# A change to a kernel

A Trainium2 kernel in Tile. Each change is traced through the code before it is run; then its result is given, and at the end why.

## The inputs

From the reference program:

~~~python
kernel_name = 'mk_decoder_preln_d1_seqx_r8_d90bc3'
~~~

The reference program's inputs, by name, type and shape:

~~~text
x: float32 [64, 64, 128]
ctx_1024: float32 [64, 64, 128]
L0_attn_W_DQ: float32 [128, 32]
L0_attn_b_DQ: float32 [32]
L0_attn_W_UQ: float32 [32, 1024]
L0_attn_b_UQ: float32 [1024]
L0_attn_W_DKV: float32 [128, 32]
L0_attn_b_DKV: float32 [32]
L0_attn_W_UK: float32 [32, 1024]
L0_attn_b_UK: float32 [1024]
L0_attn_W_UV: float32 [32, 1024]
L0_attn_b_UV: float32 [1024]
L0_attn_W_QR: float32 [32, 256]
L0_attn_b_QR: float32 [256]
L0_attn_W_KR: float32 [128, 32]
L0_attn_b_KR: float32 [32]
L0_attn_W_O: float32 [1024, 128]
L0_attn_b_O: float32 [128]
L0_xattn_Wg: float32 [128, 8]
L0_xattn_bg: float32 [8]
L0_xattn_W1: float32 [8, 128, 512]
L0_xattn_b1: float32 [8, 512]
L0_xattn_W2: float32 [8, 512, 128]
L0_xattn_b2: float32 [8, 128]
L0_ffn_gate_w: float32 [32, 128]
L0_ffn_gate_bias: float32 [32]
L0_ffn_w_gate: float32 [32, 64, 128]
L0_ffn_w_up: float32 [32, 64, 128]
L0_ffn_w_down: float32 [32, 128, 64]
L0_ffn_sh_gate: float32 [128, 128]
L0_ffn_sh_up: float32 [128, 128]
L0_ffn_sh_down: float32 [128, 128]
~~~

## The kernel

This version passes the check below.

~~~python
import math
from contextlib import ExitStack
import concourse.bass as bass
import concourse.tile as tile
from concourse import mybir
from concourse.masks import make_identity
from concourse._compat import with_exitstack
F32 = mybir.dt.float32
F32R = mybir.dt.float32r
BF16 = mybir.dt.bfloat16
I32 = mybir.dt.int32
U32 = mybir.dt.uint32
DRAM = bass.MemoryType.DRAM
AF = mybir.ActivationFunctionType
ALU = mybir.AluOpType
AX = mybir.AxisListType
PSUM = bass.MemoryType.PSUM
P = 128
D = 128
B, S = 64, 64
TOK = B * S
TB = 512
NBLK = TOK // TB
NB = TB // S
NT = TB // P
NTT = TOK // P
H = 8
NQ = H // 2
DC = 32
DK = DC + 1
KA = DC + 2 * DK
HG = 3
NG = (H + HG - 1) // HG
EX = 8
TOPK = 2
XT = 512
XC = XT // P
NX = (TOPK * TOK + EX * (XT - 1)) // XT
FC = 4
ER = 32
NCH = ER // 2
GR = 8
EPS = 1e-5
NEVER = -3.0e38
@with_exitstack
def decoder_kernel(ctx: ExitStack, tc: tile.TileContext, a: dict, out: bass.AP):
    nc = tc.nc
    wp = ctx.enter_context(tc.tile_pool(name="weights", bufs=1))
    sm = ctx.enter_context(tc.tile_pool(name="small", bufs=1))
    dram = ctx.enter_context(tc.tile_pool(name="dram", bufs=1, space=DRAM))
    def load(pool, name, shape, src=None, eng=None):
        t = pool.tile(shape, F32, tag=name, name=name)
        (eng or nc.sync).dma_start(out=t, in_=a[name] if src is None else src)
        return t
    def in_tiles(ap, blk):
        return ap[blk * TB : (blk + 1) * TB, :].rearrange("(n p) d -> p n d", p=P)
    xs = wp.tile([P, NTT, D], F32, tag="xs", name="xs")
    def xblk(blk):
        return xs[:, blk * NT : (blk + 1) * NT, :]
    nc.sync.dma_start(out=xblk(0), in_=in_tiles(a["x"], 0))
    ident = wp.tile([P, P], F32, tag="ident", name="ident")
    make_identity(nc, ident)
    neg_half = wp.tile([P, NT], F32, tag="neg_half", name="neg_half")
    nc.gpsimd.memset(neg_half, -0.5)
    def per_row(ap, shape):
        return ap.unsqueeze(ap.ndim).to_broadcast(shape)
    def pair(pool, name, shape):
        return [pool.tile(shape, F32R, tag=name + x, name=name + x) for x in "hl"]
    def split(hi, lo, src, hi_eng=None, lo_eng=None):
        if hi_eng is nc.vector:
            nc.vector.tensor_copy(hi, src)
        else:
            nc.scalar.copy(hi, src)
        (lo_eng or nc.vector).tensor_tensor(lo, src, hi, ALU.subtract)
    def mm3(out, w, x, start, stop):
        nc.tensor.matmul(out, lhsT=w[0], rhs=x[0], start=start, stop=False)
        nc.tensor.matmul(out, lhsT=w[0], rhs=x[1], start=False, stop=False)
        nc.tensor.matmul(out, lhsT=w[1], rhs=x[0], start=False, stop=stop)
    def moments(x):
        nt = x.shape[1]
        stats = sm.tile([P, NT, 6], F32, tag="stats", name="stats", bufs=2)
        mv = sm.tile([P, NT, 2], F32, tag="mv", name="mv", bufs=3)
        for n in range(nt):
            nc.vector.bn_stats(stats[:, n, :], x[:, n, :])
            nc.vector.bn_aggr(mv[:, n, :], stats[:, n, :])
        ve = sm.tile([P, NT], F32, tag="ve", name="ve", bufs=2)
        nc.vector.tensor_scalar(ve[:, 0:nt], mv[:, 0:nt, 1], EPS, None, ALU.add)
        rstd = sm.tile([P, NT], F32, tag="rstd", name="rstd", bufs=3)
        nc.gpsimd.tensor_tensor(rstd[:, 0:nt], ve[:, 0:nt], neg_half[:, 0:nt], ALU.pow)
        return mv, rstd
    def scaled(x, mv, rstd, pool, tag, bufs):
        xn = pool.tile([P, x.shape[1], D], F32, tag=tag, name=tag, bufs=bufs)
        for n in range(x.shape[1]):
            nc.vector.tensor_scalar(xn[:, n, :], x[:, n, :], mv[:, n, 0:1], rstd[:, n : n + 1], ALU.subtract, ALU.mult)
        return xn
    def scaled_act(x, mv, rstd, pool, tag, bufs):
        n = x.shape[1]
        off = sm.tile([P, NT], F32, tag="off", name="off", bufs=2)
        nc.vector.scalar_tensor_tensor(off[:, 0:n], mv[:, 0:n, 0], -1.0, rstd[:, 0:n], ALU.mult, ALU.mult)
        xn = pool.tile([P, n, D], F32, tag=tag, name=tag, bufs=bufs)
        for i in range(n):
            nc.scalar.activation(
                xn[:, i, :], x[:, i, :], AF.Identity, bias=off[:, i : i + 1], scale=rstd[:, i : i + 1]
            )
        return xn
    def transposed(src, ps, tag, cols=NT):
        pt = ps.tile([D, cols * P], F32, tag=tag, name="pt")
        for n in range(cols):
            nc.tensor.transpose(pt[:, n * P : (n + 1) * P], src[:, n, :], ident)
        return pt
    def transposed_back(yT, ps, tag, cols=NT):
        pt = ps.tile([P, cols, D], F32, tag=tag, name="pt")
        for n in range(cols):
            nc.tensor.transpose(pt[:, n, :], yT[:, n * P : (n + 1) * P], ident)
        return pt
    def drain(g):
        for _ in g:
            pass
    def together(main, n_main, side, n_side):
        done = 0
        for i, _ in enumerate(main):
            while side is not None and done < (i + 1) * n_side / n_main:
                if next(side, "end") == "end":
                    side = None
                done += 1
        if side is not None:
            drain(side)
    slots = dram.tile([NX * XT, D], F32, tag="slots", name="slots")
    results = dram.tile([NX * XT, D], F32, tag="results", name="results")
    xw = dram.tile([EX, P, 4, FC * P], F32, tag="xw", name="xw")
    slot = [wp.tile([P, NTT], U32, tag=f"slot{k}", name=f"slot{k}") for k in range(TOPK)]
    weight = [wp.tile([P, NTT], F32, tag=f"weight{k}", name=f"weight{k}") for k in range(TOPK)]
    expert = wp.tile([P, NX], I32, tag="expert", name="expert")
    tri = wp.tile([P, EX * EX], F32, tag="tri", name="tri")
    ctx_a = ExitStack()
    wa = ctx_a.enter_context(tc.tile_pool(name="attn_w", bufs=1))
    aa = ctx_a.enter_context(tc.tile_pool(name="attn_a", bufs=2))
    ps = ctx_a.enter_context(tc.tile_pool(name="ps_attn", bufs=2, space=PSUM))
    rt = ctx_a.enter_context(tc.tile_pool(name="route", bufs=1))
    ctx_p = ExitStack()
    prep = ctx_p.enter_context(tc.tile_pool(name="prep", bufs=1))
    w_in = load(wa, "w_in", [P, KA + P + 3])
    w_cq, w_z = w_in[:, 0:KA], w_in[:, KA : KA + P]
    b_cq, b_z, b_v = (w_in[:, KA + P + i : KA + P + i + 1] for i in range(3))
    w_qk = load(prep, "w_qk", [P, H * (KA + DC + 1)])
    w_uq = w_qk[:, 0 : H * KA].rearrange("p (h c) -> p h c", c=KA)
    w_uk = w_qk[:, H * KA : H * (KA + DC)].rearrange("p (h c) -> p h c", c=DC)
    b_uk = w_qk[:, H * (KA + DC) :]
    m = prep.tile([P, H, KA], F32, tag="m_f", name="m_f")
    for r in (DC, 3 * DC):
        nc.sync.dma_start(out=m[r : r + DC], in_=a["w_qr"])
    nc.sync.dma_start(out=xblk(1), in_=in_tiles(a["x"], 1))
    own = load(prep, "own", [HG * DK, HG])
    w_vo = load(prep, "w_vo", [P, H * (S + D + 1)])
    w_uv = w_vo[:, 0 : H * S].rearrange("p (h c) -> p h c", c=S)
    w_o = w_vo[:, H * S : H * (S + D)].rearrange("p (h c) -> p h c", c=D)
    b_uv = w_vo[:, H * (S + D) :]
    b_o = load(prep, "b_o", [1, D])
    m_hl = pair(wa, "m", [P, H, DK])
    ms_hl = pair(prep, "ms", [P, H, KA])
    vo = wa.tile([S + 1, NQ, D], F32, tag="vo", name="vo")
    b_k = wa.tile([HG * DK, NG], F32, tag="b_k", name="b_k")
    bs_k = prep.tile([KA, H], F32, tag="bs_k", name="bs_k")
    def groups():
        return [(g, HG * g, min(HG, H - HG * g)) for g in range(NG)]
    def prepare_keys():
        for i in range(2):
            hs = slice(i * H // 2, (i + 1) * H // 2)
            pm = ps.tile([DC, H // 2, KA], F32, tag="a", name="pm")
            for h in range(H // 2):
                g = i * H // 2 + h
                nc.tensor.matmul(pm[:, h, :], lhsT=w_uk[:, g, :], rhs=w_uq[:, g, :], start=True, stop=True)
            nc.vector.tensor_copy(m[0:DC, hs], pm)
            nc.scalar.copy(m[2 * DC : 3 * DC, hs], pm)
        split(*ms_hl, m)
        pb = ps.tile([KA, H], F32, tag="d", name="pbs")
        for h in range(H):
            nc.tensor.matmul(pb[:, h : h + 1], lhsT=w_uq[:, h, :], rhs=b_uk[:, h : h + 1], start=True, stop=True)
        nc.vector.tensor_copy(bs_k, pb)
    def prepare_more_keys():
        once = slice(DC, DC + DK)
        for t, ts in zip(m_hl, ms_hl):
            nc.gpsimd.tensor_copy(t, ts[:, :, once])
        w1q = prep.tile([P, H, DK], F32, tag="w1q", name="w1q")
        nc.gpsimd.tensor_copy(w1q, w_uq[:, :, once])
        pb = ps.tile([HG * DK, NG, HG], F32, tag="d", name="pb")
        for g, h, n in groups():
            nc.tensor.matmul(
                pb[0 : n * DK, g, 0:n], lhsT=w1q[:, h : h + n, :].rearrange("p h c -> p (h c)"),
                rhs=b_uk[:, h : h + n], start=True, stop=True,
            )
        for g, h, n in groups():
            t = prep.tile([HG * DK, HG], F32, tag="b_own", name="b_own", bufs=NG)
            nc.vector.tensor_tensor(t[0 : n * DK, 0:n], pb[0 : n * DK, g, 0:n], own[0 : n * DK, 0:n], ALU.mult)
            nc.vector.tensor_reduce(b_k[0 : n * DK, g : g + 1], t[0 : n * DK, 0:n], AX.X, ALU.add)
    def prepare_values():
        pv = ps.tile([S, NQ, D], F32, tag="a", name="pv")
        for q in range(NQ):
            for j in range(2):
                h = 2 * q + j
                nc.tensor.matmul(pv[:, q, :], lhsT=w_uv[:, h, :], rhs=w_o[:, h, :], start=j == 0, stop=j == 1)
        nc.scalar.copy(vo[0:S], pv)
        pb = ps.tile([1, D], F32, tag="d", name="pbx")
        for h in range(H):
            nc.tensor.matmul(pb, lhsT=b_uv[:, h : h + 1], rhs=w_o[:, h, :], start=h == 0, stop=False)
        for q in range(NQ):
            nc.tensor.matmul(pb, lhsT=b_v[0:S], rhs=vo[0:S, q, :], start=False, stop=q == NQ - 1)
        nc.vector.tensor_tensor(vo[S : S + 1, 0, :], pb, b_o, ALU.add)
    UB = 2
    units = [[0], [1]] + [[b, b + 1] for b in range(2, NBLK, UB)]
    cq2, zb2 = [], []
    kz2 = [wa.tile([KA, H, UB * NB, S], F32R, tag="kz0", name="kz0")]
    for k in range(2):
        cq2.append(wa.tile([KA, UB * NB, 2, S], F32R, tag=f"cq{k}", name=f"cq{k}"))
        zb2.append(wa.tile([P, UB * NB, 2, DC], F32, tag=f"zb{k}", name=f"zb{k}"))
    def blank(k, eng):
        eng.memset(cq2[k].bitcast(F32)[:, :, 1, :], 0.0)
        eng.memset(zb2[k], 0.0)
    az3 = [wa.tile([S + 1, NQ, P], F32, tag=f"az{k}", name=f"az{k}") for k in range(3)]
    def place(blk):
        return (0 if blk < 2 else blk // UB % 2), blk % UB * NB
    def keys(unit):
        n = len(unit)
        k, s0 = place(unit[0])
        cq, zb = cq2[k], zb2[k]
        xT = aa.tile([D, UB, TB], F32, tag="xT", name="xT", bufs=1)
        z = aa.tile([P, UB, TB], F32R, tag="z", name="z", bufs=1)
        for i, blk in enumerate(unit):
            x = xblk(blk)
            mv, rstd = moments(x)
            yield
            xn = scaled_act(x, mv, rstd, aa, "xn", 1)
            pt = transposed(xn, ps, "a")
            nc.scalar.copy(xT[:, i], pt)
            yield
            seqs = slice(s0 + i * NB, s0 + (i + 1) * NB)
            pq = ps.tile([KA, NB, S], F32, tag="a", name="pq")
            nc.tensor.matmul(pq.rearrange("p b t -> p (b t)"), lhsT=w_cq, rhs=xT[:, i], start=True, stop=True)
            nc.scalar.activation(cq[:, seqs, 0, :], pq, AF.Identity, bias=b_cq[0:KA])
            nc.vector.scalar_tensor_tensor(
                cq[0:DC, seqs, 0, :], pq[0:DC], b_cq[0:DC], cq[0:DC, seqs, 0, :], ALU.add, ALU.subtract
            )
            pz = ps.tile([P, TB], F32, tag="a", name="pz")
            nc.tensor.matmul(pz, lhsT=w_z, rhs=xT[:, i], start=True, stop=True)
            nc.scalar.activation(z[:, i], pz, AF.Identity, bias=b_z)
            nc.vector.scalar_tensor_tensor(z[S:P, i], pz[S:P], b_z[S:P], z[S:P, i], ALU.add, ALU.subtract)
            yield
            pv = ps.tile([P, NT, DC], F32, tag="d", name="pv")
            for t in range(NT):
                nc.tensor.matmul(
                    pv[:, t, :], lhsT=xT[:, i, t * P : (t + 1) * P], rhs=w_z[:, 0:DC], start=True, stop=True
                )
            for o in range(2):
                for j in range(2):
                    nc.scalar.copy(
                        zb[j * S : (j + 1) * S, s0 + i * NB + o : s0 + (i + 1) * NB : 2, j, :], pv[o * S : (o + 1) * S]
                    )
            yield
        if n == 1:
            kz = kz2[k]
            for h in range(H):
                pk = ps.tile([KA, NB, S], F32, tag="a", name="pks")
                o = pk.rearrange("p b t -> p (b t)")
                nc.tensor.matmul(o, lhsT=ms_hl[0][:, h, :], rhs=z[:, 0], start=True, stop=False)
                nc.tensor.matmul(o, lhsT=ms_hl[1][0:S, h, :], rhs=z[0:S, 0], start=False, stop=True)
                t = kz[:, h, s0 : s0 + NB, :]
                nc.scalar.activation(t, pk, AF.Identity, bias=bs_k[:, h : h + 1])
                r = slice(2 * DC, KA - 1)
                nc.vector.scalar_tensor_tensor(t[r], pk[r], bs_k[r, h : h + 1], t[r], ALU.add, ALU.subtract)
                if h % 2:
                    yield
            return
        kz = kz2[k]
        for g, h0, hn in groups():
            rows = hn * DK
            kk = [aa.tile([HG * DK, UB, TB], F32R, tag=f"kk{x}", name=f"kk{x}", bufs=3) for x in "hl"]
            for i in range(n):
                pk = ps.tile([HG * DK, TB], F32, tag="a", name="pk")
                w = [t[:, h0 : h0 + hn, :].rearrange("p h c -> p (h c)") for t in m_hl]
                nc.tensor.matmul(pk[0:rows], lhsT=w[0], rhs=z[:, i], start=True, stop=False)
                nc.tensor.matmul(pk[0:rows], lhsT=w[1][0:S], rhs=z[0:S, i], start=False, stop=True)
                b = b_k[0:rows, g : g + 1]
                nc.scalar.activation(kk[0][0:rows, i], pk[0:rows], AF.Identity, bias=b)
                nc.vector.scalar_tensor_tensor(
                    kk[1][0:rows, i], pk[0:rows], b, kk[0][0:rows, i], ALU.add, ALU.subtract
                )
                if i < n - 1:
                    yield
            seqs = slice(s0, s0 + n * NB)
            for j in range(hn):
                for r0, width, src in ((0, DC, kk[0]), (DC, DK, kk[0]), (DC + DK, DK, kk[1])):
                    nc.sync.dma_start(
                        out=kz[r0 : r0 + width, h0 + j, seqs, :].rearrange("c b t -> c (b t)").bitcast(F32),
                        in_=src[j * DK : j * DK + width, 0:n].rearrange("c i t -> c (i t)").bitcast(F32),
                    )
            yield
    scale = 1.0 / math.sqrt(D + DC)
    prs, ats, atTs, x_mv, xns = {}, {}, {}, {}, {}
    def scores(t):
        k, s0 = place(t // NT)
        s0 += t % NT * 2
        prs[t] = ps.tile([P, H, S], F32, tag="b", name="pr")
        for i in range(2):
            nc.tensor.matmul(
                prs[t], lhsT=cq2[k].rearrange("p b k t -> p (b k t)")[:, (2 * s0 + i) * S : (2 * s0 + i + 2) * S],
                rhs=kz2[k][:, :, s0 + i, :], start=i == 0, stop=i == 1,
            )
    def relative(t):
        shape = [P, H, S]
        pr = prs.pop(t)
        mx = sm.tile([P, H], F32, tag="amx", name="amx", bufs=2)
        nc.vector.tensor_reduce(mx, pr, AX.X, ALU.max)
        ats[t] = aa.tile(shape, F32, tag="at", name="at", bufs=4)
        nc.vector.tensor_tensor(ats[t], pr, per_row(mx, shape), ALU.subtract)
    def exponent(t):
        nc.scalar.activation(ats[t], ats[t], AF.Exp, scale=scale)
    def weighted(t):
        den = sm.tile([P, H], F32, tag="aden", name="aden", bufs=2)
        nc.vector.tensor_reduce(den, ats[t], AX.X, ALU.add)
        nc.vector.reciprocal(den, den)
        nc.gpsimd.tensor_tensor(ats[t], ats[t], per_row(den, [P, H, S]), ALU.mult)
    def turned(t):
        pt = ps.tile([P, NQ, P], F32, tag="c", name="pt_at")
        at = ats.pop(t)
        for q in range(NQ):
            nc.tensor.transpose(pt[:, q, :], at[:, 2 * q : 2 * q + 2, :].rearrange("p h t -> p (h t)"), ident)
        atTs[t] = aa.tile([P, NQ, P], F32, tag="atT", name="atT")
        nc.scalar.copy(atTs[t], pt)
    def values(t):
        k, s0 = place(t // NT)
        s0 += t % NT * 2
        pu = ps.tile([S, NQ, P], F32, tag="c", name="pu")
        atT = atTs.pop(t)
        for i in range(2):
            r = slice(i * S, (i + 1) * S)
            nc.tensor.matmul(
                pu[:, :, r], lhsT=zb2[k][:, s0 + i].rearrange("p j c -> p (j c)"), rhs=atT[:, :, r],
                start=True, stop=True,
            )
        nc.scalar.copy(az3[t % 3][0:S], pu)
    def added(t):
        az = az3[t % 3]
        po = ps.tile([P, D], F32, tag="d", name="po")
        for q in range(NQ):
            r = slice(0, S + 1 if q == 0 else S)
            nc.tensor.matmul(po, lhsT=az[r, q, :], rhs=vo[r, q, :], start=q == 0, stop=q == NQ - 1)
        nc.vector.tensor_tensor(xs[:, t, :], po, xs[:, t, :], ALU.add)
    sent = []
    def send(t):
        last = t >= NTT - NT
        xn = xns[t if last else t // NT * NT]
        for k in range(TOPK):
            i = nc.gpsimd.indirect_dma_start(
                out=slots[:, :], out_offset=bass.IndirectOffsetOnAxis(ap=slot[k][:, t : t + 1], axis=0),
                in_=xn[:, 0 if last else t % NT, :], in_offset=None,
            )
            for j in sent:
                tc.declare_no_dep(i.ins, j.ins, reason="every slot is written once")
            sent.append(i)
    def routing():
        wg = load(rt, "wg", [D, EX])
        bg = load(rt, "bg", [P, EX], a["bg"].partition_broadcast(P))
        nc.sync.dma_start(out=tri, in_=a["tri"].partition_broadcast(P))
        tri_b = rt.tile([P, P], BF16, tag="tri_b", name="tri_b")
        ones_b = rt.tile([P, P], BF16, tag="ones_b", name="ones_b")
        nc.gpsimd.memset(ones_b, 1.0)
        nc.gpsimd.memset(tri_b, 1.0)
        nc.gpsimd.affine_select(
            out=tri_b, in_=tri_b, compare_op=ALU.is_gt, fill=0.0, base=0, pattern=[[1, P]], channel_multiplier=-1
        )
        count = rt.tile([P, 32], F32, tag="count", name="count")
        nc.gpsimd.iota(count, [[1, 32]], channel_multiplier=0, allow_small_or_imprecise_dtypes=True)
        zero = rt.tile([P, D], F32, tag="zero", name="zero")
        nc.gpsimd.memset(zero, 0.0)
        shape = [P, NTT, EX]
        lg = rt.tile(shape, F32, tag="lg", name="lg")
        for blk in range(NBLK):
            cx = rt.tile([D, TB], F32, tag="ctx", name="ctx", bufs=3)
            nc.sync.dma_start(out=cx, in_=a["ctxT"][:, blk * TB : (blk + 1) * TB])
            pl = ps.tile([P, NT, EX], F32, tag="d", name="pl")
            for n in range(NT):
                nc.tensor.matmul(pl[:, n, :], lhsT=cx[:, n * P : (n + 1) * P], rhs=wg, start=True, stop=True)
            s = slice(blk * NT, (blk + 1) * NT)
            nc.vector.tensor_tensor(lg[:, s], pl, bg.unsqueeze(1).to_broadcast([P, NT, EX]), ALU.add)
            yield
        for i in range(NX):
            nc.sync.dma_start(
                out=slots[i * XT : (i + 1) * XT, :].rearrange("(p r) d -> p r d", p=P),
                in_=zero.unsqueeze(1).to_broadcast([P, XC, D]),
            )
        top = rt.tile(shape, F32, tag="top8", name="top8")
        idx = rt.tile(shape, U32, tag="idx8", name="idx8")
        for n in range(NTT):
            nc.vector.max(top[:, n, :], lg[:, n, :])
            nc.vector.max_index(idx[:, n, :], top[:, n, :], lg[:, n, :])
            if n % 8 == 7:
                yield
        ex = rt.tile([P, NTT], F32, tag="ex", name="ex")
        nc.vector.tensor_tensor(ex, top[:, :, 1], top[:, :, 0], ALU.subtract)
        nc.scalar.activation(ex, ex, AF.Exp)
        nc.vector.tensor_scalar(weight[0], ex, 1.0, None, ALU.add)
        nc.vector.reciprocal(weight[0], weight[0])
        nc.vector.tensor_tensor(weight[1], ex, weight[0], ALU.mult)
        best = rt.tile([P, TOPK, NTT], F32, tag="best2", name="best2")
        one = [rt.tile(shape, F32, tag=f"one{k}", name=f"one{k}") for k in range(TOPK)]
        numbers = count[:, 0:EX].unsqueeze(1).to_broadcast(shape)
        for k in range(TOPK):
            nc.vector.tensor_copy(best[:, k, :], idx[:, :, k])
            nc.vector.tensor_tensor(one[k], numbers, per_row(best[:, k, :], shape), ALU.is_equal)
        mask = rt.tile(shape, BF16, tag="mask", name="mask")
        nc.vector.tensor_tensor(mask, one[0], one[1], ALU.add)
        yield
        pp = ps.tile(shape, F32, tag="d", name="pp")
        nc.tensor.matmul(
            pp.rearrange("p n e -> p (n e)"), lhsT=tri_b, rhs=mask.rearrange("p n e -> p (n e)"),
            start=True, stop=False,
        )
        for s in range(1, NTT):
            nc.tensor.matmul(
                pp[:, s:].rearrange("p n e -> p (n e)"), lhsT=ones_b,
                rhs=mask[:, 0 : NTT - s].rearrange("p n e -> p (n e)"), start=False, stop=s == NTT - 1,
            )
        mine = rt.tile([P, EX], F32, tag="mine", name="mine")
        nc.vector.tensor_reduce(mine, mask.rearrange("p n e -> p e n"), AX.X, ALU.add)
        mine_b = rt.tile([P, EX], BF16, tag="mine_b", name="mine_b")
        nc.vector.tensor_copy(mine_b, mine)
        pn = ps.tile([P, EX], F32, tag="d", name="pn")
        nc.tensor.matmul(pn, lhsT=ones_b, rhs=mine_b, start=True, stop=True)
        yield
        square = [P, EX, EX]
        full = rt.tile([P, EX], F32, tag="full", name="full")
        nc.vector.tensor_scalar(full, count[:, 0:EX], float(XT), None, ALU.mult)
        t8 = rt.tile(square, F32, tag="t8", name="t8")
        tiles = rt.tile([P, EX], F32, tag="tiles", name="tiles")
        nc.vector.tensor_copy(tiles, pn)
        nc.vector.tensor_tensor(t8, per_row(tiles, square), full.unsqueeze(1).to_broadcast(square), ALU.is_gt)
        nc.vector.tensor_reduce(tiles, t8, AX.X, ALU.add)
        base = rt.tile([P, EX], F32, tag="base", name="base")
        nc.vector.tensor_tensor(
            t8, tri.rearrange("p (e j) -> p e j", j=EX), tiles.unsqueeze(1).to_broadcast(square), ALU.mult
        )
        nc.vector.tensor_reduce(base, t8, AX.X, ALU.add)
        nc.vector.tensor_tensor(tiles, tiles, base, ALU.add)
        past = rt.tile([P, NX, EX], F32, tag="past", name="past")
        nc.vector.tensor_tensor(
            past, per_row(count[:, 0:NX], [P, NX, EX]), tiles.unsqueeze(1).to_broadcast([P, NX, EX]), ALU.is_ge
        )
        ef = rt.tile([P, NX], F32, tag="ef", name="ef")
        nc.vector.tensor_reduce(ef, past, AX.X, ALU.add)
        nc.vector.tensor_scalar(expert, ef, float(EX - 1), None, ALU.min)
        nc.vector.tensor_scalar(base, base, float(XT), None, ALU.mult)
        pos = rt.tile(shape, F32, tag="pos", name="pos")
        nc.vector.tensor_tensor(pos, pp, base.unsqueeze(1).to_broadcast(shape), ALU.add)
        yield
        for k in range(TOPK):
            nc.vector.tensor_tensor(one[k], one[k], pos, ALU.mult)
            nc.vector.tensor_reduce(best[:, k, :], one[k], AX.X, ALU.add)
            nc.vector.tensor_copy(slot[k], best[:, k, :])
        yield
    def expert_weights():
        for e in range(EX):
            for k in range(2):
                st = stg.tile([P, FC * P], F32, tag="st", name="st", bufs=2)
                if k == 0:
                    nc.sync.dma_start(out=st, in_=a["w1"][e])
                else:
                    nc.sync.dma_start(
                        out=st.rearrange("p (c d) -> p c d", d=D), in_=a["w2"][e].rearrange("(c p) d -> p c d", p=P)
                    )
                w = stg.tile([P, 2, FC * P], F32R, tag="wsp", name="wsp", bufs=2)
                split(w[:, 0], w[:, 1], st)
                nc.sync.dma_start(out=xw[e, :, 2 * k : 2 * k + 2, :], in_=w.bitcast(F32))
                yield
    idle = prep.tile([P, TB], BF16, tag="idle", name="idle")
    nc.vector.memset(idle, 0.0)
    warm = ps.tile([P, TB], F32, tag="b", name="warm")
    for i in range(12):
        nc.tensor.matmul(warm, lhsT=idle[:, 0:P], rhs=idle, start=True, stop=True)
    blank(0, nc.vector)
    first = keys(units[0])
    for i in range(2):
        next(first)
    prepare_keys()
    drain(first)
    blank(1, nc.gpsimd)
    for k in range(3):
        nc.gpsimd.memset(az3[k][S : S + 1, 0, :], 1.0)
    scores(0)
    route = routing()
    next(route)
    prepare_values()
    nc.sync.dma_start(
        out=xs[:, 2 * NT :, :], in_=a["x"][2 * TB :, :].rearrange("(n p) d -> p n d", p=P)
    )
    experts = expert_weights()
    todo = []
    routed = False
    side, unit = None, 1
    lag = 6
    nkeys = {1: 4 + H // 2, UB: (4 + NG) * UB}
    for t in range(NTT + lag):
        blk = t // NT
        if t == NT:
            prepare_more_keys()
            ctx_p.close()
            stg = ctx_a.enter_context(tc.tile_pool(name="staged", bufs=1))
            kz2.append(stg.tile([KA, H, UB * NB, S], F32R, tag="kz1", name="kz1"))
        if side is None and unit < len(units) and t >= units[unit - 1][0] * NT + (2 if unit > 2 else 0):
            side = keys(units[unit])
            left = NT * len(units[unit - 1])
            per = nkeys[len(units[unit])] / (left * (0.8 if unit == 1 else 0.4))
            done = want = 0
            unit += 1
        def some(part):
            nonlocal side, done, want
            if side is None:
                return
            want += per * part
            while done < want and side is not None:
                done += 1
                if next(side, "end") == "end":
                    side = None
        if 0 <= t - 1 < NTT:
            weighted(t - 1)
        if t < NTT:
            relative(t)
        if 0 <= t - 2 < NTT:
            turned(t - 2)
        some(0.34)
        if t < NTT:
            exponent(t)
        if 0 <= t - 3 < NTT:
            values(t - 3)
        some(0.33)
        if 0 <= t - 4 < NTT:
            added(t - 4)
            b, i = (t - 4) // NT, (t - 4) % NT
            if b == NBLK - 1:
                x = xs[:, t - 4 : t - 3, :]
                x_mv[t - 4] = moments(x)
            elif i == NT - 1:
                x_mv[b * NT] = moments(xblk(b))
        if t - 5 in x_mv or (t - 5) - NT + 1 in x_mv:
            i = min(x_mv)
            n = 1 if i >= NTT - NT else NT
            xns[i] = scaled(xs[:, i : i + n, :], *x_mv.pop(i), aa, "xo", 5)
            todo += range(i, i + n)
        if t + 1 < NTT:
            if t % NT == NT - 1 and side is not None and units[unit - 1][0] <= blk + 1:
                drain(side)
                side = None
            scores(t + 1)
        some(0.33)
        if not routed:
            routed = next(route, "end") == "end"
            if t < NT:
                routed = routed or next(route, "end") == "end"
                routed = routed or next(route, "end") == "end"
        else:
            if t > NT:
                next(experts, None)
            for _ in range(2 if len(todo) > 2 * NT else 1):
                if todo:
                    send(todo.pop(0))
    drain(experts)
    for t in todo:
        send(t)
    ctx_a.close()
    wf = ctx.enter_context(tc.tile_pool(name="ffn_w", bufs=1))
    f_gate, f_up = (pair(wf, n, [D, NCH + 1, P]) for n in ("f_gate", "f_up"))
    f_down = pair(wf, "f_down", [P, NCH + 1, D])
    gate_w = pair(wf, "gate_w", [D, ER])
    gate_b = load(wf, "gate_b", [P, ER], a["gate_b"].partition_broadcast(P))
    ctx_x = ExitStack()
    xa = ctx_x.enter_context(tc.tile_pool(name="expert_a", bufs=2))
    ps = ctx_x.enter_context(tc.tile_pool(name="ps_expert", bufs=2, space=PSUM))
    def ffn_weights():
        def one(pr, at, src):
            st = xa.tile([P, 512], F32, tag="st", name="st")
            if src.ndim == 2:
                v = st[:, 0 : src.shape[-1]]
            else:
                v = st[:, 0 : src.shape[-1] * src.shape[-2]].rearrange("p (c d) -> p c d", d=src.shape[-1])
            nc.sync.dma_start(out=v, in_=src)
            split(at(pr[0]), at(pr[1]), v)
        one(gate_w, lambda t: t, a["gate_w"])
        yield
        for k in [NCH, *range(0, NCH, 4)]:
            s = slice(k, k + (1 if k == NCH else 4))
            for pr, n in ((f_gate, "f_gate"), (f_up, "f_up"), (f_down, "f_down")):
                one(pr, lambda t: t[:, s, :], a[n][:, s, :])
                yield
    def fetch(i):
        e = nc.sync.value_load(expert[0:1, i : i + 1], min_val=0, max_val=EX - 1)
        w = xa.tile([P, 4, FC * P], F32R, tag="w", name="w", bufs=3)
        nc.sync.dma_start(out=w.bitcast(F32), in_=xw[bass.ds(e, 1)].rearrange("o p k f -> (o p) k f"))
        b = xa.tile([P, FC + 1], F32, tag="b", name="b", bufs=3)
        nc.sync.dma_start(out=b, in_=a["b12"][bass.ds(e, 1)].rearrange("o p k -> (o p) k"))
        x = xa.tile([P, XC, D], F32, tag="x", name="x", bufs=3)
        nc.sync.dma_start(out=x, in_=slots[i * XT : (i + 1) * XT, :].rearrange("(p c) d -> p c d", c=XC))
        return w, b, x
    def expert_tiles():
        fetched = {i: fetch(i) for i in range(2)}
        xTs = {}
        def turn(i):
            pt = transposed(fetched[i][2], ps, "t", XC)
            xTs[i] = [xa.tile([D, XT], F32R, tag=f"xT{k}", name=f"xT{k}") for k in "hl"]
            split(*xTs[i], pt)
        turn(0)
        hs, pys = {}, {}
        def finish(i):
            yT = xa.tile([D, XT], F32, tag="yT", name="yT")
            nc.scalar.activation(yT, pys.pop(i), AF.Identity, bias=fetched[i][1][:, FC : FC + 1])
            return yT
        def store(i, yT):
            pt = transposed_back(yT, ps, "t", XC)
            y = xa.tile([P, XC, D], F32, tag="y", name="y")
            nc.scalar.copy(y, pt)
            nc.sync.dma_start(out=results[i * XT : (i + 1) * XT, :].rearrange("(p c) d -> p c d", c=XC), in_=y)
        def up(i, f):
            w, b, _ = fetched[i]
            ph = ps.tile([P, XT], F32, tag="ph", name="ph", bufs=3)
            s = slice(f * P, (f + 1) * P)
            mm3(ph, (w[:, 0, s], w[:, 1, s]), xTs[i], True, True)
            h = xa.tile([P, XT], F32, tag="h", name="h", bufs=3)
            nc.scalar.activation(h, ph, AF.Relu, bias=b[:, f : f + 1])
            hs[i, f] = [xa.tile([P, XT], F32R, tag=f"h{k}", name=f"h{k}", bufs=4) for k in "hl"]
            split(*hs[i, f], h, hi_eng=nc.vector if f % 2 else None)
        def down(i, f):
            if f == 0:
                pys[i] = ps.tile([D, XT], F32, tag="py", name="py")
            w = fetched[i][0]
            s = slice(f * P, (f + 1) * P)
            mm3(pys[i], (w[:, 2, s], w[:, 3, s]), hs.pop((i, f)), f == 0, f == FC - 1)
        steps = [(i, f) for i in range(NX) for f in range(FC)]
        lag = 2
        y = {}
        for k in range(len(steps) + lag + 3):
            if k < len(steps):
                i, f = steps[k]
                if f == 0 and i + 2 < NX:
                    fetched[i + 2] = fetch(i + 2)
                up(i, f)
                if f == 1 and i + 1 < NX:
                    turn(i + 1)
            if 0 <= k - lag < len(steps):
                i, f = steps[k - lag]
                down(i, f)
                if f == FC - 1:
                    y[i] = finish(i)
            if k - lag - 2 >= 0 and (k - lag - 2) % FC == FC - 1 and (k - lag - 2) // FC < NX:
                i = (k - lag - 2) // FC
                store(i, y.pop(i))
                fetched.pop(i)
            yield
    together(expert_tiles(), NX * FC, ffn_weights(), 18)
    ctx_x.close()
    fa = ctx.enter_context(tc.tile_pool(name="ffn_a", bufs=2))
    ps = ctx.enter_context(tc.tile_pool(name="ps_ffn", bufs=1, space=PSUM))
    gathered = {}
    def gather(blk):
        g = [fa.tile([P, NT, D], F32, tag=f"g{k}", name=f"g{k}") for k in range(TOPK)]
        gathered[blk] = g
        for n in range(NT):
            t = blk * NT + n
            for k in range(TOPK):
                nc.gpsimd.indirect_dma_start(
                    out=g[k][:, n, :], out_offset=None, in_=results[:, :],
                    in_offset=bass.IndirectOffsetOnAxis(ap=slot[k][:, t : t + 1], axis=0),
                )
            yield
    def routed_weights(xT):
        pl = ps.tile([P, NT, ER], F32, tag="t", name="pl")
        for n in range(NT):
            mm3(pl[:, n, :], [t[:, n * P : (n + 1) * P] for t in xT], gate_w, True, True)
        shape = [P, NT, ER]
        groups = [P, NT * GR, 4]
        scores = sm.tile(shape, F32, tag="scores", name="scores")
        nc.scalar.activation(scores, pl, AF.Sigmoid)
        yield
        sc = sm.tile(shape, F32, tag="sc", name="sc")
        nc.vector.tensor_tensor(sc, scores, gate_b.unsqueeze(1).to_broadcast(shape), ALU.add)
        g4 = sc.rearrange("p n (g k) -> p (n g) k", k=4)
        pairs = sm.tile([P, NT * GR, 6], F32, tag="pairs", name="pairs")
        nc.vector.tensor_tensor(pairs[:, :, 0:3], g4[:, :, 0:3], g4[:, :, 1:4], ALU.add)
        nc.vector.tensor_tensor(pairs[:, :, 3:5], g4[:, :, 0:2], g4[:, :, 2:4], ALU.add)
        nc.vector.tensor_tensor(pairs[:, :, 5:6], g4[:, :, 0:1], g4[:, :, 3:4], ALU.add)
        best = sm.tile([P, NT, GR], F32, tag="best", name="best")
        nc.vector.tensor_reduce(best.rearrange("p n g -> p (n g)"), pairs, AX.X, ALU.max)
        yield
        chosen = sm.tile([P, NT, GR], F32, tag="chosen", name="chosen")
        top4 = sm.tile([P, NT, GR], F32, tag="top4", name="top4")
        for n in range(NT):
            nc.vector.max(top4[:, n, :], best[:, n, :])
        nc.vector.memset(top4[:, :, 4:GR], NEVER)
        for n in range(NT):
            nc.vector.match_replace(chosen[:, n, :], top4[:, n, :], best[:, n, :], NEVER)
        nc.vector.tensor_tensor(chosen, chosen, best, ALU.not_equal)
        masked = sm.tile(shape, F32, tag="masked", name="masked")
        nc.vector.tensor_tensor(
            masked.rearrange("p n (g k) -> p (n g) k", k=4), g4,
            per_row(chosen.rearrange("p n g -> p (n g)"), groups), ALU.mult,
        )
        nc.vector.tensor_scalar(masked, masked, 0.0, None, ALU.add)
        yield
        left = sm.tile(shape, F32, tag="left", name="left")
        for n in range(NT):
            top = sm.tile([P, 8], F32, tag="top", name="top", bufs=4)
            nc.vector.max(top, masked[:, n, :])
            nc.vector.match_replace(left[:, n, :], top, masked[:, n, :], NEVER)
        c = sm.tile(shape, F32, tag="c32", name="c32")
        nc.vector.tensor_tensor(c, left, masked, ALU.not_equal)
        nc.vector.tensor_tensor(c, c, scores, ALU.mult)
        den = sm.tile([P, NT], F32, tag="den", name="den")
        nc.vector.tensor_reduce(den, c, AX.X, ALU.add)
        nc.vector.tensor_scalar(den, den, 1e-20, 0.4, ALU.add, ALU.mult)
        nc.vector.reciprocal(den, den)
        nc.vector.tensor_tensor(c, c, per_row(den, shape), ALU.mult)
        yield
        pt = ps.tile([ER, TB], F32, tag="t", name="pt")
        for n in range(NT):
            nc.tensor.transpose(pt[:, n * P : (n + 1) * P], c[:, n, :], ident)
        cT = fa.tile([ER, TB], F32, tag="c32T", name="c32T")
        nc.scalar.copy(cT, pt)
        d = dram.tile([ER, TB], F32, tag="c32d", name="c32d", bufs=2)
        nc.sync.dma_start(out=d, in_=cT)
        yield d
    ready = {}
    def begin(blk):
        x = xblk(blk)
        g = gathered.pop(blk)
        xT = [fa.tile([D, TB], F32R, tag=f"xT{k}", name=f"xT{k}") for k in "hl"]
        ready[blk] = [xT, None]
        pt = ps.tile([D, TB], F32, tag="t", name="pt")
        for n in range(NT):
            t = blk * NT + n
            for k in range(TOPK):
                nc.vector.scalar_tensor_tensor(
                    x[:, n, :], g[k][:, n, :], weight[k][:, t : t + 1], x[:, n, :], ALU.mult, ALU.add
                )
            mv, rstd = moments(x[:, n : n + 1, :])
            xn = scaled_act(x[:, n : n + 1, :], mv, rstd, fa, "xn", 4)
            s = slice(n * P, (n + 1) * P)
            nc.tensor.transpose(pt[:, s], xn[:, 0, :], ident)
            split(xT[0][:, s], xT[1][:, s], pt[:, s])
            if n % 2:
                yield
        for d in routed_weights(xT):
            ready[blk][1] = d
            yield
    def routed_experts(blk):
        x = xblk(blk)
        acc = ps.tile([D, TB], F32, tag="acc", name="acc")
        order = [NCH, *range(NCH)]
        hs, cs = {}, [None]
        xT, cd = ready[blk]
        def up(k):
            if k < NCH:
                if k % 2 == 0:
                    cs[0] = fa.tile([P, 2, TB], F32, tag="c", name="c")
                    rows = cd.rearrange("(k j) t -> j k t", j=2)
                    for j in range(2):
                        nc.sync.dma_start(
                            out=cs[0][j * 64 : (j + 1) * 64], in_=rows[j, k : k + 2, :].partition_broadcast(64)
                        )
                c = cs[0][:, k % 2, :]
            pg = ps.tile([P, TB], F32, tag="ps", name="pg", bufs=5)
            mm3(pg, (f_gate[0][:, k, :], f_gate[1][:, k, :]), xT, True, True)
            pu = ps.tile([P, TB], F32, tag="ps", name="pu", bufs=5)
            mm3(pu, (f_up[0][:, k, :], f_up[1][:, k, :]), xT, True, True)
            g = fa.tile([P, TB], F32, tag="g", name="g", bufs=3)
            nc.scalar.activation(g, pg, AF.Silu)
            gu = fa.tile([P, TB], F32, tag="gu", name="gu", bufs=6)
            nc.vector.tensor_tensor(gu, g, pu, ALU.mult)
            if k < NCH:
                nc.gpsimd.tensor_tensor(gu, gu, c, ALU.mult)
            hs[k] = [fa.tile([P, TB], F32R, tag=f"h{i}", name=f"h{i}", bufs=3) for i in "hl"]
            split(*hs[k], gu)
        def down(k):
            mm3(acc, (f_down[0][:, k, :], f_down[1][:, k, :]), hs.pop(k), k == order[0], k == order[-1])
        lag = 2
        for j in range(len(order) + lag):
            if j < len(order):
                up(order[j])
            if j >= lag:
                down(order[j - lag])
            yield
        yT = fa.tile([D, TB], F32, tag="yT", name="yT", bufs=1)
        nc.scalar.copy(yT, acc)
        yield
        pt = transposed_back(yT, ps, "t2")
        nc.vector.tensor_tensor(x, pt, x, ALU.add)
        nc.sync.dma_start(out=in_tiles(out, blk), in_=x)
        yield
    def next_block(blk):
        yield from begin(blk)
        if blk + 1 < NBLK:
            yield from gather(blk + 1)
    ctx.enter_context(tc.manual_schedule(engines={mybir.EngineType.Pool}))
    drain(gather(0))
    drain(begin(0))
    drain(gather(1))
    for blk in range(NBLK):
        together(routed_experts(blk), 18, next_block(blk + 1) if blk + 1 < NBLK else None, 24)
def laid_out(i):
    import numpy as np
    g = {k: np.asarray(v) for k, v in i.items()}
    f = np.float32
    def c(v):
        return np.ascontiguousarray(v)
    at, xa, ff = "L0_attn_", "L0_xattn_", "L0_ffn_"
    stack = [*range(DC), *range(DK), *range(DK)]
    def heads(w, b, width):
        return np.concatenate([w, b[None]], 0).reshape(DK, H, width).transpose(2, 1, 0)[:, :, stack]
    def flat(v):
        return v.reshape(P, -1)
    def column(v):
        return np.concatenate([v, np.zeros(P - len(v), f)])[:, None]
    def per_head(w):
        return w.reshape(DC, H, D).transpose(2, 1, 0)
    w_uv = np.zeros((D, NQ, 2, 2, DC), f)
    for j in range(2):
        w_uv[:, :, j, j, :] = per_head(g[at + "W_UV"])[:, j::2, :]
    z_w = np.concatenate([g[at + "W_DKV"], g[at + "W_KR"]], 1)
    z_b = np.concatenate([g[at + "b_DKV"], g[at + "b_KR"]])
    b_dq, one = g[at + "b_DQ"], np.ones(1, f)
    def columns(routed, shared):
        m = np.concatenate([routed.reshape(ER * 64, D), shared], 0)
        return c(m.reshape(NCH + 1, P, D).transpose(2, 0, 1))
    down = np.concatenate(
        [g[ff + "w_down"].transpose(0, 2, 1).reshape(ER * 64, D), g[ff + "sh_down"].T], 0
    )
    return {
        "x": g["x"].reshape(TOK, D),
        "ctxT": c(g["ctx_1024"].reshape(TOK, D).T),
        "w_in": c(np.concatenate([
            g[at + "W_DQ"], g[at + "W_DQ"], np.zeros((D, 1), f), g[at + "W_DQ"], np.zeros((D, 1), f), z_w, z_w,
            column(np.concatenate([b_dq, b_dq, one, b_dq, one])), column(np.concatenate([z_b, z_b])),
            column(np.concatenate([g[at + "b_DKV"]] * 2)),
        ], 1)),
        "w_qk": c(np.concatenate([
            flat(heads(g[at + "W_UQ"], g[at + "b_UQ"], D)), flat(per_head(g[at + "W_UK"])), g[at + "b_UK"].reshape(H, D).T
        ], 1)),
        "w_qr": c(heads(g[at + "W_QR"], g[at + "b_QR"], DC)),
        "own": c(np.repeat(np.eye(HG, dtype=f), DK, 0)),
        "w_vo": c(np.concatenate([
            flat(w_uv), flat(g[at + "W_O"].reshape(H, D, D).transpose(1, 0, 2)), g[at + "b_UV"].reshape(H, D).T
        ], 1)),
        "b_o": g[at + "b_O"][None],
        "wg": g[xa + "Wg"],
        "bg": g[xa + "bg"],
        "tri": c(np.tril(np.ones((8, 8), f), -1).reshape(-1)),
        "b12": c(np.concatenate([g[xa + "b1"].reshape(EX, FC, P), g[xa + "b2"][:, None]], 1).transpose(0, 2, 1)),
        "w1": g[xa + "W1"],
        "w2": g[xa + "W2"],
        "gate_w": c(g[ff + "gate_w"].T),
        "gate_b": g[ff + "gate_bias"],
        "f_gate": columns(g[ff + "w_gate"], g[ff + "sh_gate"]),
        "f_up": columns(g[ff + "w_up"], g[ff + "sh_up"]),
        "f_down": c(down.reshape(NCH + 1, P, D).transpose(1, 0, 2)),
    }
def kernel(**inputs):
    import concourse.bacc as bacc
    from concourse.bass_utils import run_bass_kernel_spmd
    nc = bacc.Bacc("TRN2", target_bir_lowering=False, num_devices=1)
    arrays, aps = {}, {}
    for name, v in laid_out(inputs).items():
        arrays[f"in_{name}"] = v
        aps[name] = nc.dram_tensor(f"in_{name}", v.shape, mybir.dt.from_np(v.dtype), kind="ExternalInput").ap()
    out = nc.dram_tensor("out_x", (TOK, D), F32, kind="ExternalOutput").ap()
    with tile.TileContext(nc, schedule_with_timeline_sim=True) as tc:
        decoder_kernel(tc, aps, out)
    r = run_bass_kernel_spmd(nc, [arrays], core_ids=[0])
    return r.results[0]["out_x"].reshape(B, S, D)
~~~

## The check

Each version is built for the chip and then run in the instruction-level simulator with its race detector on. The run must end, and the outputs must be finite and agree with the reference within bounds. A version can fail by a data race, a semaphore race, a deadlock, NaN or inf, wrong values, a read of memory that it has not written, or a refusal by the build. The simulator fills memory that was never written with NaN and refuses most reads of bytes that still belong to an earlier tile. Tile gives a tile its slot at its first write; tiles of one tag take their slots in the order in which the code first writes them, while other ready work may be reordered; a deadlock over slots is found when the kernel is built.

## Change 1, to the kernel above

~~~diff
--- before.py
+++ after.py
@@ -658,17 +658,14 @@
     fa = ctx.enter_context(tc.tile_pool(name="ffn_a", bufs=2))
     ps = ctx.enter_context(tc.tile_pool(name="ps_ffn", bufs=1, space=PSUM))
     gathered = {}
-    def gather(blk):
-        g = [fa.tile([P, NT, D], F32, tag=f"g{k}", name=f"g{k}") for k in range(TOPK)]
-        gathered[blk] = g
-        for n in range(NT):
-            t = blk * NT + n
-            for k in range(TOPK):
-                nc.gpsimd.indirect_dma_start(
-                    out=g[k][:, n, :], out_offset=None, in_=results[:, :],
-                    in_offset=bass.IndirectOffsetOnAxis(ap=slot[k][:, t : t + 1], axis=0),
-                )
-            yield
+    def gather(blk, n, k):
+        if n == 0 and k == 0:
+            gathered[blk] = [fa.tile([P, NT, D], F32, tag=f"g{k}", name=f"g{k}") for k in range(TOPK)]
+        t = blk * NT + n
+        nc.gpsimd.indirect_dma_start(
+            out=gathered[blk][k][:, n, :], out_offset=None, in_=results[:, :],
+            in_offset=bass.IndirectOffsetOnAxis(ap=slot[k][:, t : t + 1], axis=0),
+        )
     def routed_weights(xT):
         pl = ps.tile([P, NT, ER], F32, tag="t", name="pl")
         for n in range(NT):
@@ -725,83 +722,143 @@
         d = dram.tile([ER, TB], F32, tag="c32d", name="c32d", bufs=2)
         nc.sync.dma_start(out=d, in_=cT)
         yield d
-    ready = {}
-    def begin(blk):
+    order = [NCH, *range(NCH)]
+    CH = len(order)
+    xTs, pts, cds, cs, pgu, gus, hs, accs, lns = {}, {}, {}, {}, {}, {}, {}, {}, {}
+    def summed(blk, n):
+        t = blk * NT + n
+        x = xs[:, t, :]
+        for k in range(TOPK):
+            nc.vector.scalar_tensor_tensor(
+                x, gathered[blk][k][:, n, :], weight[k][:, t : t + 1], x, ALU.mult, ALU.add
+            )
+        lns[t] = moments(xs[:, t : t + 1, :])
+    def normalised(blk, n):
+        t = blk * NT + n
+        lns[t] = scaled_act(xs[:, t : t + 1, :], *lns.pop(t), fa, "xn", 3)
+    def turned(blk, n):
+        if n == 0:
+            xTs[blk] = [fa.tile([D, TB], F32R, tag=f"xT{k}", name=f"xT{k}") for k in "hl"]
+            pts[blk] = ps.tile([D, TB], F32, tag="t", name="pt")
+        s = slice(n * P, (n + 1) * P)
+        nc.tensor.transpose(pts[blk][:, s], lns.pop(blk * NT + n)[:, 0, :], ident)
+        nc.scalar.copy(xTs[blk][0][:, s], pts[blk][:, s])
+    def rest(blk, n):
+        s = slice(n * P, (n + 1) * P)
+        nc.vector.tensor_tensor(xTs[blk][1][:, s], pts[blk][:, s], xTs[blk][0][:, s], ALU.subtract)
+    def start(blk):
+        for n in range(NT + 3):
+            for i, part in enumerate((summed, normalised, turned, rest)):
+                if 0 <= n - i < NT:
+                    part(blk, n - i)
+            yield
+        for cds[blk] in routed_weights(xTs[blk]):
+            yield
+    def up(q):
+        blk, k = q // CH, order[q % CH]
+        pgu[q] = [ps.tile([P, TB], F32, tag="ps", name=n, bufs=5) for n in ("pg", "pu")]
+        for p, w in zip(pgu[q], (f_gate, f_up)):
+            mm3(p, (w[0][:, k, :], w[1][:, k, :]), xTs[blk], True, True)
+    def gate(q):
+        gus[q] = fa.tile([P, TB], F32, tag="g", name="g", bufs=GB)
+        nc.scalar.activation(gus[q], pgu[q][0], AF.Silu)
+    def gated(q):
+        nc.vector.tensor_tensor(gus[q], gus[q], pgu.pop(q)[1], ALU.mult)
+    def combine(blk, i):
+        cs[blk, i] = fa.tile([P, 2, TB], F32, tag="c", name="c", bufs=3)
+        rows = cds[blk].rearrange("(k j) t -> j k t", j=2)
+        for j in range(2):
+            nc.sync.dma_start(
+                out=cs[blk, i][j * 64 : (j + 1) * 64], in_=rows[j, 2 * i : 2 * i + 2, :].partition_broadcast(64)
+            )
+    def weighted(q):
+        blk, k = q // CH, order[q % CH]
+        if k < NCH:
+            nc.gpsimd.tensor_tensor(gus[q], gus[q], cs[blk, k // 2][:, k % 2, :], ALU.mult)
+    def high(q):
+        hs[q] = [fa.tile([P, TB], F32R, tag=f"h{i}", name=f"h{i}", bufs=4) for i in "hl"]
+        nc.scalar.copy(hs[q][0], gus[q])
+    def low(q):
+        nc.vector.tensor_tensor(hs[q][1], gus.pop(q), hs[q][0], ALU.subtract)
+    def down(q):
+        blk, k = q // CH, order[q % CH]
+        if q % CH == 0:
+            accs[blk] = ps.tile([D, TB], F32, tag="acc", name="acc")
+        mm3(accs[blk], (f_down[0][:, k, :], f_down[1][:, k, :]), hs.pop(q), q % CH == 0, q % CH == CH - 1)
+    def end(blk):
+        yT = fa.tile([D, TB], F32, tag="yT", name="yT", bufs=1)
+        nc.scalar.copy(yT, accs.pop(blk))
+        yield
         x = xblk(blk)
-        g = gathered.pop(blk)
-        xT = [fa.tile([D, TB], F32R, tag=f"xT{k}", name=f"xT{k}") for k in "hl"]
-        ready[blk] = [xT, None]
-        pt = ps.tile([D, TB], F32, tag="t", name="pt")
-        for n in range(NT):
-            t = blk * NT + n
-            for k in range(TOPK):
-                nc.vector.scalar_tensor_tensor(
-                    x[:, n, :], g[k][:, n, :], weight[k][:, t : t + 1], x[:, n, :], ALU.mult, ALU.add
-                )
-            mv, rstd = moments(x[:, n : n + 1, :])
-            xn = scaled_act(x[:, n : n + 1, :], mv, rstd, fa, "xn", 4)
-            s = slice(n * P, (n + 1) * P)
-            nc.tensor.transpose(pt[:, s], xn[:, 0, :], ident)
-            split(xT[0][:, s], xT[1][:, s], pt[:, s])
-            if n % 2:
-                yield
-        for d in routed_weights(xT):
-            ready[blk][1] = d
-            yield
-    def routed_experts(blk):
-        x = xblk(blk)
-        acc = ps.tile([D, TB], F32, tag="acc", name="acc")
-        order = [NCH, *range(NCH)]
-        hs, cs = {}, [None]
-        xT, cd = ready[blk]
-        def up(k):
-            if k < NCH:
-                if k % 2 == 0:
-                    cs[0] = fa.tile([P, 2, TB], F32, tag="c", name="c")
-                    rows = cd.rearrange("(k j) t -> j k t", j=2)
-                    for j in range(2):
-                        nc.sync.dma_start(
-                            out=cs[0][j * 64 : (j + 1) * 64], in_=rows[j, k : k + 2, :].partition_broadcast(64)
-                        )
-                c = cs[0][:, k % 2, :]
-            pg = ps.tile([P, TB], F32, tag="ps", name="pg", bufs=5)
-            mm3(pg, (f_gate[0][:, k, :], f_gate[1][:, k, :]), xT, True, True)
-            pu = ps.tile([P, TB], F32, tag="ps", name="pu", bufs=5)
-            mm3(pu, (f_up[0][:, k, :], f_up[1][:, k, :]), xT, True, True)
-            g = fa.tile([P, TB], F32, tag="g", name="g", bufs=3)
-            nc.scalar.activation(g, pg, AF.Silu)
-            gu = fa.tile([P, TB], F32, tag="gu", name="gu", bufs=6)
-            nc.vector.tensor_tensor(gu, g, pu, ALU.mult)
-            if k < NCH:
-                nc.gpsimd.tensor_tensor(gu, gu, c, ALU.mult)
-            hs[k] = [fa.tile([P, TB], F32R, tag=f"h{i}", name=f"h{i}", bufs=3) for i in "hl"]
-            split(*hs[k], gu)
-        def down(k):
-            mm3(acc, (f_down[0][:, k, :], f_down[1][:, k, :]), hs.pop(k), k == order[0], k == order[-1])
-        lag = 2
-        for j in range(len(order) + lag):
-            if j < len(order):
-                up(order[j])
-            if j >= lag:
-                down(order[j - lag])
-            yield
-        yT = fa.tile([D, TB], F32, tag="yT", name="yT", bufs=1)
-        nc.scalar.copy(yT, acc)
-        yield
         pt = transposed_back(yT, ps, "t2")
         nc.vector.tensor_tensor(x, pt, x, ALU.add)
         nc.sync.dma_start(out=in_tiles(out, blk), in_=x)
         yield
-    def next_block(blk):
-        yield from begin(blk)
-        if blk + 1 < NBLK:
-            yield from gather(blk + 1)
-    ctx.enter_context(tc.manual_schedule(engines={mybir.EngineType.Pool}))
-    drain(gather(0))
-    drain(begin(0))
-    drain(gather(1))
-    for blk in range(NBLK):
-        together(routed_experts(blk), 18, next_block(blk + 1) if blk + 1 < NBLK else None, 24)
+    HOLD, RATE, START1, GB = 9, 0.6, 3, 10
+    def weigh_at(q):
+        if 0 < q < CH:
+            return max(q + 1, HOLD + int((q - 1) * RATE))
+        return q + 1
+    ctx.enter_context(tc.manual_schedule(engines={
+        mybir.EngineType.PE, mybir.EngineType.DVE, mybir.EngineType.Activation, mybir.EngineType.Pool
+    }))
+    for n in range(3):
+        for k in range(TOPK):
+            gather(0, n, k)
+    first = start(0)
+    next(first)
+    for k in range(TOPK):
+        gather(0, 3, k)
+    for n in range(NT + 2):
+        next(first)
+    for n in range(NT):
+        for k in range(TOPK):
+            gather(1, n, k)
+    NQC = NBLK * CH
+    at = {}
+    for q in range(NQC):
+        w = weigh_at(q)
+        for i, part in enumerate((weighted, high, low, down)):
+            at.setdefault(w + i, {}).setdefault(part, []).append(q)
+        if order[q % CH] < NCH and order[q % CH] % 2 == 0:
+            c = w - 5 if q >= CH else max(w - 5, HOLD - 1)
+            if q >= 7:
+                c = max(c, weigh_at(q - 5))
+            at.setdefault(c, {}).setdefault(combine, []).append(q)
+    starts, ends = [first], []
+    for s in range(NQC + 6):
+        now = at.get(s, {})
+        for b in range(1, NBLK):
+            if s == (START1 if b == 1 else (b - 1) * CH):
+                starts.append(start(b))
+        for q in now.get(high, ()):
+            high(q)
+        if s < NQC:
+            up(s)
+            gate(s)
+        if 0 <= s - 1 < NQC:
+            gated(s - 1)
+        for q in now.get(weighted, ()):
+            weighted(q)
+        b, i = s // CH + 2, s % CH - 4
+        if b < NBLK and 0 <= i < NT * TOPK:
+            gather(b, i // TOPK, i % TOPK)
+        for q in now.get(low, ()):
+            low(q)
+        for q in now.get(down, ()):
+            down(q)
+            if q % CH == CH - 1:
+                ends.append(end(q // CH))
+        for g in list(starts):
+            if next(g, "end") == "end":
+                starts.remove(g)
+        for g in list(ends):
+            if next(g, "end") == "end":
+                ends.remove(g)
+        for q in now.get(combine, ()):
+            combine(q // CH, order[q % CH] // 2)
+    for g in ends:
+        drain(g)
 def laid_out(i):
     import numpy as np
     g = {k: np.asarray(v) for k, v in i.items()}
~~~

### Trace

1. The diff, hunk by hunk.
- `gather(blk, n, k)` issues one indirect DMA per call; tags `g0`, `g1` (2 slots each).
- `begin`/`routed_experts` become `summed`, `normalised`, `turned`, `rest`, `start`: tags `xTh`, `xTl` (2), `xn` (4 to 3), PSUM `t` (1).
- `up`, `gate`, `gated`, `combine`, `weighted`, `high`, `low`, `down`: PSUM `ps` (5), `g` (3 to 10, absorbing `gu`'s 6), `c` (2 to 3), `hh`/`hl` (3 to 4), PSUM `acc` (1).
- `end`: `yT` (1), PSUM `t2` (1).
- The driver: `weigh_at`, table `at`, loop over `s`; `manual_schedule` grows from Pool to PE, DVE, Activation and Pool.

2. Names. `turned` and `weighted` are redefined in the same function scope. The attention loop calls the earlier ones before the second `def` executes. `GB` is read by `gate` only when called, after its assignment. `for cds[blk] in routed_weights(...)` is legal and leaves the DRAM tile from the fifth yield. The names close.

3. Space. PSUM: `t` 1 + `ps` 5 + `acc` 1 + `t2` 1 = 8 banks, exactly all. SBUF growth is `g` +14 KiB, `gu` -12, `h` +4, `c` +4, `xn` -0.5, about 10 KiB. `fa` is near 72 KiB, `wf` near 52 KiB, `xs` 16 KiB; far below 208 KiB.

4. Gathers. Before the loop, blocks 0 and 1 fill both slots. In the loop `b = s // CH + 2`, `i = s % CH - 4`: gather(2) runs at s=4..11 and reuses block 0's slot, whose `summed` calls were all before the loop. gather(3) runs at s=21..28, after block 1's `summed` at s=3..6. start(3) begins at s=34. The last, gather(7), runs at s=89..96 and start(7) at s=102. Every read follows its write.

5. Start timing. A start takes 7 steps plus 5 yields, 12 calls. `first` had 7 before the loop, so `cds[0]` is set at s=4. start(1) covers s=3..14, start(2) s=17..28. Could the one `t` bank be taken out of order? The last `t` use of block 0 is at s=4, and turned(1,0) comes at s=5. `xT` of block 2 is first written at s=19, after up(16) at s=16. Both close.

6. Combine. weigh_at gives q=1,2: 9; 3,4: 10; 5: 11; 6,7: 12; 8,9: 13; 10: 14; 11,12: 15; 13,14: 16; 15: 17; 16: max(17, 9+int(15*0.6)=18)=18; q=17: 18; q=18: 19. The combine for q=7 is at max(8, weigh_at(2)=9)=9, behind weighted(2) in the same iteration and before weighted(7) at 12. The combine for q=18 is at max(14, weigh_at(13)=16)=16, after `cds[1]` at s=14. For q=22 it is at s=18, behind weighted(16). The three `c` slots close.

7. Tag `g`. gate(11) is the twelfth tile and 10 slots exist; q=0 is free at s=3, so q=1 must be free. `low(1)` is at w+2=11, coded after gate(11). Is this a cycle? low(1) is on VectorE and needs high(1) (s=10) and, in queue order, gated(10), which needs gate(10). None lies behind gate(11). No cycle.

8. Tag `h`. At s=12, high(5) needs a fifth slot while q=1..4 are live. It waits for down(1), coded later at s=12, on TensorE behind up(12). up(12) needs `ps` banks freed by gated(10) and gate(11), both earlier. At s=14, high(9) waits for down(5), whose low(5) was at s=13; at s=19, high(17) waits for down(13), low at s=18. No dependency returns to the waiting copy, so these close.

9. Tag `ps`. up(s) finds only pu(s-1) necessarily live; gate(s-1) and gated(s-2) are earlier. Three banks of five suffice.

10. Tag `acc`, one slot. The parts are at w, w+1, w+2, w+3, so `down(16)` is at s=18+3=21 and `down(17)` is at s=18+3=21 too. Float check: 15*0.6 rounds to 9.0, so int gives 9. The list at s=21 is `[16, 17]`, both run inside
`for q in now.get(down, ()): down(q)`.
down(16) closes block 0 and only does `ends.append(end(q // CH))`; a generator body has not run yet. down(17) immediately makes `accs[1] = ps.tile([D, TB], F32, tag="acc", ...)` and writes it. The only slot still belongs to `accs[0]`, whose last reader `nc.scalar.copy(yT, accs.pop(blk))` is traced later, in the `ends` loop. The first matmul of down(17) therefore waits for that copy.

11. Can the copy be reached? Between them in the code is `for g in list(starts)`. At s=21 start(2) is at n=4 (n=0 at s=17), so it runs normalised(2,3), turned(2,2), rest(2,1). `turned` issues `nc.tensor.transpose(pts[blk][:, s], ...)` and then `nc.scalar.copy(xTs[blk][0][:, s], pts[blk][:, s])`.
TensorE code order: down(16), down(17), transpose(2,2).
ScalarE code order: copy of xT(2,2), then copy of yT.
With both engines held to code order by `manual_schedule`, down(17) waits for the yT copy, the yT copy stands behind the xT copy, the xT copy waits for transpose(2,2), and the transpose stands behind down(17). The ring is closed.

12. Could a free scheduler escape? It would move the yT copy ahead of the xT copy, since yT needs only down(16). The new line names `PE` and `Activation` in `manual_schedule`, which removes that freedom as its name reads; its body is not printed. The Trainium skill's PSUM page also has matmuls complete in program order and the ScalarE queue strict FIFO, so hardware offers no way round.

13. Other block edges. down(33) is at 34+3=37 and down(34) at 38; the yT copy of block 1 is coded at the end of s=37, before down(34). Only the 0-to-1 edge collides, because weigh_at delays q=16 by one step. The tail: down(135) at s=139, end at 139..141, inside range(142).

14. Weighing. Step 10 with step 11 is a slot cycle fixed by the order in the code, independent of timing. No race, unwritten read or space fault precedes it. The forecast is a deadlock over the `acc` slot, found at build; the doubt left is how strictly `manual_schedule` orders.

Verdict before the run: it deadlocks (chance of passing: 12 in 100).

### Result

The version deadlocked.

~~~text
DeadlockException: Deadlock detected!
Tile acc_5425 (needed by I-5426, InstMatmult from kernel.py::76) is waiting for a slot of tag 'acc' (without tag= or offset=, a tile's tag is its name) of pool 'ps_ffn' (bufs=1); all of that tag's slots are held by acc_4832.
Tile c_5470 (needed by I-5471, InstDMACopy from kernel.py::771) is waiting for a slot of tag 'c' (without tag= or offset=, a tile's tag is its name) of pool 'ffn_a' (bufs=3); all of that tag's slots are held by c_5274, c_5314, c_5398.
If the tiles on a line above must be live at the same time, raise bufs= for their tag or give some of them another tag.
  line 928, in kernel: with tile.TileContext(nc, schedule_with_timeline_sim=True) as tc:
~~~

## Trying a fix

Steps 10 and 11 found this: acc_5425 is block 1's accumulator, acc_4832 block 0's, held until the yT copy. c_5470's wait is likely downstream of that stall. Exempting q=16 from the delayed schedule puts down(16) one step before down(17), which restores the later edges' spacing.

~~~diff
--- before.py
+++ after.py
@@ -797,5 +797,5 @@
     HOLD, RATE, START1, GB = 9, 0.6, 3, 10
     def weigh_at(q):
-        if 0 < q < CH:
+        if 0 < q < CH - 1:
             return max(q + 1, HOLD + int((q - 1) * RATE))
         return q + 1
~~~

weigh_at(16) becomes 17, so down(16) and the yT copy fall at s=20 and down(17) at s=21. At s=18, high(15) and high(16) now both wait for down(11) and down(12), coded later in that step; those need only up(18) and lows from s=17, so no ring forms. weighted(16) still follows gated(16) at s=17, and no combine time or slot count changes. A hidden second fault is the remaining doubt. Chance of passing: 88 in 100.

The patched version passed the check.

The patch cures the fault for the check: `down(16)` and block 0's `yT` copy are now coded before `down(17)`, though the patched version was not run on a chip. The run bears out that neither the `acc` nor the `c` wait survives; it does not show separately that the second followed from the first. Only q=16's extra step of delay is given up. `HOLD` and `RATE` no longer move `down(16)`, so retuning them cannot bring this collision back; a larger value could still code `down(15)` after the closing `down(16)`.

## Why change 1 failed

The rule comes from the code: with PE and Activation held to code order, nothing that the copy freeing the one-slot `acc` needs or stands behind may wait on the next write to `acc`. A write coded before the last use that frees its slot is safe where this holds, as with the `h` copies of step 8. Before the change, `routed_experts` coded the `yT` copy before the next block's `routed_experts` began, and `manual_schedule` named Pool alone.

The `c` line, which the trace did not foresee, is likely a consequence. `rest(2, 1)` reads the `t` bank after the stuck `transpose(2, 2)` writes it, so it stalls VectorE. `gated(21)` and `weighted(21)` follow, and the latter is the last reader of the oldest of the three `c` tiles.

On a chip. The build stops while the instructions are being ordered, so no program exists and nothing reaches a chip.

The trace in hindsight. The forecast was right, and steps 10 and 11 decided it with the correct ring. Step 8 is false in "`ps` banks freed by gated(10) and gate(11)": up(12) writes the 25th and 26th `ps` tiles of five slots, so it needs gated(9) and gate(10); its conclusion stands. Step 12 read `manual_schedule` by its name, its body not printed; the deadlock supports that reading. The trace did not foresee the `c` line of the message. The patched version's pass shows no second fault behind the first.

To carry over. When a software pipeline is flattened with engines held to code order and a stage delay rounded by a rate, compute the stage times at each block edge, and check that the last reader of a tile whose slot the next block needs neither needs nor stands behind anything that waits on the next block's first write. Coding that reader before the write is the simple way to keep this.
